# A change to a kernel

A Trainium2 kernel in raw Bass. Each change is traced through the code before it is run; then its result is given, and at the end why.

## The inputs

The reference program's inputs, by name, type and shape:

~~~text
x: float32 [8, 512, 256]
ctx_1024: float32 [8, 1601, 256]
L0_attn_Wq: float32 [256, 256]
L0_attn_bq: float32 [256]
L0_attn_Wk: float32 [256, 256]
L0_attn_bk: float32 [256]
L0_attn_Wv: float32 [256, 256]
L0_attn_bv: float32 [256]
L0_attn_Wo: float32 [256, 256]
L0_attn_bo: float32 [256]
L0_attn_rel_k: float32 [41, 16]
L0_attn_rel_v: float32 [41, 16]
L0_xattn_wq: float32 [256, 1024]
L0_xattn_wk: float32 [256, 1024]
L0_xattn_wv: float32 [256, 1024]
L0_xattn_wo: float32 [1024, 256]
L0_xattn_bo: float32 [256]
L0_xattn_w1: float32 [256, 1024]
L0_xattn_b1: float32 [1024]
L0_xattn_w2: float32 [1024, 256]
L0_xattn_b2: float32 [256]
L0_xattn_ln1_g: float32 [256]
L0_xattn_ln1_b: float32 [256]
L0_xattn_ln2_g: float32 [256]
L0_xattn_ln2_b: float32 [256]
L0_ffn_w_gate: float32 [704, 256]
L0_ffn_w_up: float32 [704, 256]
L0_ffn_w_down: float32 [256, 704]
~~~

## The kernel

This version passes the check below. Parts that the changes do not touch are left out, as marked.

~~~python
import numpy as np
NB, S, E, H, HD = 8, 512, 256, 16, 16
T = S // 128
MAX_REL = 20
VD = HD + 1
EV = H * VD
BAND = 2 * MAX_REL
NREL = BAND + 1
PAD = MAX_REL
ROW = PAD + S + PAD
WIN = 128 + BAND
FAR = 128 + MAX_REL
NFAR = S - FAR
WP = WIN + NFAR
SKEW = WIN + 1
REGION = 128 * SKEW
CTX = 1601
# ... lines 18 to 20 left out
INNER = XH * XD
NM = INNER // 128
MLP = 1024
NF = MLP // 128
FF = 704
NFF = (FF + 127) // 128
FLAST = FF - (NFF - 1) * 128
QB = 16
EPS = 1e-5
HG = 4
NG = H // HG
GR = 88
NGR = FF // GR
BIG = 3.0e38
BINADE, TO_ROUND = 0x40800000, 0x0B400000
ROUND = 1.5 * 2.0 ** 22
UNDER = 2.0 ** -24 - 1.0
# ... lines 38 to 44 stand in the diff
STORES = 2 * PARTS + 16
PASSES = 2
CSTEPS = PASSES * CT
HALF = INNER // PASSES
MP = NM // PASSES
# ... lines 50 to 59 left out
LOADS_K = ((0, 3), (3, 6), (6, 8))
OWN = {"dve_start": 60, "dve_prep": 8, "dve_norm": 2, "dve_scale": 1, "dve_attn": 8, "dve_tail": 63,
       "pool_tail": 4}
def build(nc, bass, mybir, d, out):
# ... lines 64 to 68 left out
    with ctx:
        def sb(name, shape, dt=f32):
            return ctx.enter_context(nc.sbuf_tensor(name, shape, dt))
        starts = []
        def sem(name, start=1):
            made = ctx.enter_context(nc.semaphore(name))
            starts.append((made, start))
            return made
        wq_s, wk_s = sb("wq_s", [128, 2, E]), sb("wk_s", [128, 2, E])
        wv_s, wo_s = sb("wv_s", [128, 2, E]), sb("wo_s", [128, 2, E])
        cwq, cwk, cwv = sb("cwq", [128, 2, INNER]), sb("cwk", [128, 2, INNER]), sb("cwv", [128, 2, INNER])
# ... lines 80 to 82 left out
        cols = sb("cols", [128, 22])
        C_G1, C_B1, C_G2, C_B2, C_FAR = 12, 14, 16, 18, 20
# ... lines 85 to 90 left out
        wgT, wuT, wdT = sb("wgT", [128, 2, FF]), sb("wuT", [128, 2, FF]), sb("wdT", [128, NFF, E])
        zeros = sb("zeros", [128, 512], bf16)
        xin = sb("xin", [128, T, E])
        M = sb("M", [128, NM, E])
# ... lines 95 to 103 left out
        arena = sb("arena", [128, ARENA])
        used = [0]
        def carve(n, shape, at=None):
            lo = used[0] if at is None else at
            used[0] = lo + n
            assert used[0] <= ARENA, used[0]
            v = arena[:, lo:lo + n]
            if len(shape) == 2:
                return v.rearrange("p (a b) -> p a b", a=shape[0])
            if len(shape) == 3:
                return v.rearrange("p (a b c) -> p a b c", a=shape[0], b=shape[1])
            return v
# ... lines 116 to 122 left out
        far_at = used[0]
        Kfar = carve(H * NFAR // 2, (H * NFAR // 2,)).bitcast(bf16).rearrange("p (h s) -> p h s", h=H)
        band_at = used[0]
        Pband = carve(T * H * BAND, (T, H, BAND))
        only_attn = band_at + T * H * NREL + T * H
# ... lines 128 to 137 left out
        ctx_at = used[0]
# ... lines 139 to 145 left out
        xnT, xn = carve(1024, (2, 512)), carve(1024, (T, E))
        assert used[0] <= H * S // 2 + H * 64
        QT, KT = (carve(1024, (2, S), ot_at + 1024 * i) for i in range(2))
# ... lines 149 to 151 left out
        Rb = carve(T * H * NREL, (T, H, NREL), band_at)
# ... lines 153 to 159 left out
        assert used[0] <= only_attn
        zf = carve(1024, (T, E), vcur_at)
        xq = zf
        gs = carve(2 * FF, (2, FF), only_attn)
        xqT = carve(1024, (2, 512))
        qv, qe = (carve(2 * FF, (2, FF)) for _ in range(2))
        gt_at = used[0]
        used[0] += 2 * 2 * FF
        qc = carve(2 * FF, (2, FF))
# ... lines 169 to 184 stand in the diff
        bias_scr, prob_scr, q_scr, k_scr, far_scr = d["bias_scr"], d["prob_scr"], d["q_scr"], d["k_scr"], d["far_scr"]
        waits_alone = sem("waits_alone")
        consts_loaded = sem("consts_loaded")
        attn_w_loaded = sem("attn_w_loaded")
        ctx_w_loaded = sem("ctx_w_loaded")
        ffn_w_loaded = sem("ffn_w_loaded")
        zeros_stored = sem("zeros_stored")
        setup_pool = sem("setup_pool")
        tables_ready = sem("tables_ready")
# ... lines 194 to 210 left out
        x_loaded = sem("x_loaded")
# ... lines 212 to 219 left out
        v_ready = sem("v_ready")
        vcur_ready = sem("vcur_ready")
        vcur_moved = sem("vcur_moved")
        r_psum = sem("r_psum")
        r_act = sem("r_act")
# ... lines 225 to 231 stand in the diff
        ct_psum = sem("ct_psum")
        ct_ready = sem("ct_ready")
        ck_psum = sem("ck_psum")
# ... lines 235 to 241 left out
        gt_act = sem("gt_act")
        gt_dve = sem("gt_dve")
        kvt_psum = sem("kvt_psum")
        kvt_ready = sem("kvt_ready")
        m_psum = sem("m_psum")
        m_act = sem("m_act")
# ... lines 248 to 250 left out
        part2_ready = sem("part2_ready")
        far_stored = sem("far_stored")
        parts_stored = sem("parts_stored")
        k_loaded = sem("k_loaded")
        q_loaded = [sem(f"q_loaded{g}") for g in range(NG)]
        scores_ready = sem("scores_ready")
        scores_biased = sem("scores_biased")
        margins_zero = sem("margins_zero")
        far_ready = sem("far_ready")
        far_part = sem("far_part")
# ... lines 261 to 304 left out
        quant_out = sem("quant_out", 3)
        qwT_psum = sem("qwT_psum")
        qwT_ready = sem("qwT_ready")
# ... lines 308 to 317 left out
        class Steps:
# ... lines 319 to 325 left out
            def close(self):
                assert self.n == OWN[self.name], (self.name, self.n)
# ... lines 328 to 333 left out
        def norm_stats(eng, st, srcs, var, lo=0, have_stats=False):
            hi = lo + len(srcs)
# ... lines 336 to 344 left out
        def norm_apply(eng, srcs, outs, done, inv, turn, lo=0):
# ... lines 346 to 348 left out
        def quant_scale(eng, st, X, p, parts, n, k, divide=True):
            nb = n // QB
            eng.wait_ge(quant_out, k + 2)
            st(eng.tensor_reduce(am[0:parts, p, 0:nb], X.rearrange("p (b c) -> p b c", c=QB), AX.X, ALU.max,
                                 apply_absolute_value=True))
            eng.wait_ge(st.sem, st.all())
            st(eng.tensor_scalar(qsc[0:parts, p, 0:nb], am[0:parts, p, 0:nb], 1.0 / 6.0, 1e-12, ALU.mult, ALU.max))
            eng.wait_ge(st.sem, st.all())
            st(eng.reciprocal(qrc[0:parts, p, 0:nb], qsc[0:parts, p, 0:nb]))
            eng.wait_ge(st.sem, st.all())
            under = eng.tensor_scalar(qrc[0:parts, p, 0:nb], qrc[0:parts, p, 0:nb], UNDER, None, ALU.mult)
            if not divide:
                under.then_inc(quant_s, 1)
                return
            st(under)
            eng.wait_ge(st.sem, st.all())
            quant_divide(eng, X, p, parts, n)
# ... lines 366 to 369 left out
        def quant_round(eng, st, p, parts, n, k):
            v, e, q = qv[0:parts, p, 0:n], qe[0:parts, p, 0:n], qc[0:parts, p, 0:n]
            eng.wait_ge(quant_v, k + 2)
            st(eng.tensor_scalar(e.bitcast(i32), v.bitcast(i32), BINADE, TO_ROUND, ALU.bitwise_and, ALU.bitwise_or))
            eng.wait_ge(st.sem, st.all())
            st(eng.scalar_tensor_tensor(v, e, ROUND, v, ALU.max, ALU.add))
            eng.wait_ge(st.sem, st.all())
            eng.scalar_tensor_tensor(q, e, ROUND, v, ALU.max, ALU.subtract).then_inc(quant_c, 1)
        def quant_finish(eng, X, p, parts, n, k):
            eng.wait_ge(quant_c, k + 2)
            eng.sem_inc(waits_alone, 1)
            eng.tensor_tensor(X.rearrange("p (b c) -> p b c", c=QB), qc[0:parts, p, 0:n].rearrange("p (b c) -> p b c", c=QB),
                              bcast(qsc[0:parts, p, 0:n // QB], QB), ALU.mult).then_inc(quant_out, 1)
        wjobs = [("g", GR, 2 * E, i) for i in range(NGR // 2)] + [("u", GR, 2 * E, i) for i in range(NGR // 2)] \
            + [("d", 128, FF, i) for i in range(2)]
        NQ0 = len(wjobs)
# ... lines 386 to 389 left out
        def wsrc(kind, i):
            if kind == "d":
# ... lines 392 to 397 stand in the diff
            return CLAST if i == CT - 1 else 128
        def cstep(nb, i):
            n = CSTEPS * nb + i + 2
            return max(n, 1) if isinstance(n, int) else n
        def ctile(nb, i):
            n = CT * nb + i + 2
            return max(n, 1) if isinstance(n, int) else n
        def all_slots(slot, nb):
            for i in range(FIRST, CSTEPS):
                slot(nb, i)
        with nc.Block() as first:
            @first.sync
            def _(sp):
# ... lines 411 to 414 left out
        def _(sp):
            for dst, src in ((ident, "ident"), (mass_mask, "mass_mask"), (pair_mask, "pair_mask"), (pack, "pack"),
                             (rows, "rows"), (cols, "cols"), (bdk, "bdk"), (bdv, "bdv"), (bdr, "bdr")):
# ... lines 418 to 434 stand in the diff
                        src = d["ctx"][ds(nb, 1), lo * 128:hi * 128, :].rearrange("o (k p) e -> p (o k) e", p=128)
                        sp.dma_start(cn[:, lo:hi, :], src).then_inc(ctx_loaded[k], 16)
                    else:
                        src = d["ctx"][ds(nb, 1), lo * 128:CTX, :].rearrange("o p e -> (o p) e")
                        sp.dma_start(cn[0:CLAST, lo, :], src).then_inc(ctx_loaded[k], 16)
            def load_x(nb):
                sp.wait_ge(y2_res, T * nb + 1)
                sp.sem_inc(waits_alone, 1)
                sp.dma_start(xin[:], d["x"][ds(nb, 1)].rearrange("o (t p) e -> p (o t) e", p=128)).then_inc(x_loaded, 16)
# ... lines 444 to 446 left out
            def heads_out(dst, slot, c):
                return dst[slot * HD:(slot + 1) * HD, c * HC:(c + 1) * HC, :].rearrange("d h s -> h d s")
            def store_eb(nb, t, g):
                sp.wait_ge(eb_ready, NG * (T * nb + t) + g + 2)
                sp.sem_inc(waits_alone, 1)
                sp.dma_start(bias_scr[t, g * HG:(g + 1) * HG].rearrange("h (p r) -> p h r", r=SKEW)[:, :, BAND:BAND + 128],
                             Eb[:, eb_slot(t, g), :, :]).then_inc(eb_stored[g], 16)
            def load_window(nb, t, g):
                m = (nb * T + t) * NG + g
                if t or g > 1:
                    sp.wait_ge(scores_biased, (m - 1) * HG + 1)
# ... lines 458 to 468 stand in the diff
                load_window(nb, 0, g)
            def prepare(nb):
                sp.wait_ge(part1_ready, 2 * nb + 2)
                sp.sem_inc(waits_alone, 1)
                sp.wait_ge(part2_ready, 2 * nb + 2)
                sp.sem_inc(waits_alone, 1)
                for i in range(PARTS):
                    for c in range(2):
                        sp.dma_start(heads_out(k_scr, i, c), kparts[:, i, c, :]).then_inc(parts_stored, 16)
                sp.wait_ge(far_ready, 3 * (nb + 1) + 1)
                sp.sem_inc(waits_alone, 1)
                sp.wait_ge(far_part, 2 * (nb + 1) + 1)
# ... lines 481 to 487 stand in the diff
                            for c in range(2):
                                sp.dma_start(heads_out(q_scr, slot, c), qparts[:, part, c, :]).then_inc(parts_stored, 16)
# ... lines 490 to 505 stand in the diff
                sp.sem_inc(waits_alone, 1)
                for lo, hi in LOADS_K:
                    sp.dma_start(Kp[lo * HD:hi * HD, :, :], k_scr[0:(hi - lo) * HD]).then_inc(k_loaded, 16)
                for g in range(NG):
# ... lines 510 to 518 stand in the diff
            store_eb(0, 0, 2)
            store_eb(0, 0, 3)
            with sp.Fori(0, NB) as b:
# ... lines 522 to 526 left out
                def load_band(t, g):
                    sp.wait_ge(p_stored[g % 2], 16 * ((b * T + t) * 2 + g // 2 + 1) + 1)
                    sp.sem_inc(waits_alone, 1)
                    sp.dma_start(Pband[:, t, g * HG:(g + 1) * HG, :],
                                 prob_scr[t, g * HG:(g + 1) * HG, :].rearrange("h (p r) -> p h r", r=SKEW)[:, :, 0:BAND]).then_inc(band_loaded[t], 16)
# ... lines 532 to 565 left out
                store_out(2)
                first_window(b + 1, 1, quant_c)
# ... lines 568 to 591 stand in the diff
                    n, p = crows(i), i % 2
                    root(pool, crs[0:n, p:p + 1], c_var, c_rstd, ctile(nb, i) - 1)
# ... lines 594 to 596 left out
            def add_bo(nb):
                pool.wait_ge(xn_ready, T * (nb + 1) + 1)
                pool.sem_inc(waits_alone, 1)
                pool.tensor_tensor(xin[:], xin[:], rows[:, V_BO:V_BO + 1, :].broadcast_to([128, T, E]), ALU.add)\
                    .then_inc(xb_ready, 1)
            def far_edge(nb, t, g):
# ... lines 603 to 608 stand in the diff
                pool.tensor_tensor(Eb[:, eb_slot(t, g), :, :], tail_mask[:].unsqueeze(1).broadcast_to([128, HG, 128]),
                                   bcast(Rb[:, t, g * HG:(g + 1) * HG, BAND], 128), ALU.mult).then_inc(eb_ready, 1)
            def key_rest(nb):
                pool.wait_ge(far_ready, 3 * nb + 2)
                pool.sem_inc(waits_alone, 1)
                pool.wait_ge(part0_ready, 2 * nb + 2)
                pool.sem_inc(waits_alone, 1)
                pool.tensor_tensor(Krest[:], KT[:], kparts[:, 0], ALU.subtract).then_inc(rest_ready, 1)
# ... lines 617 to 623 stand in the diff
                pool.tensor_tensor(Qrest, QT[:], qparts[:, 0], ALU.subtract).then_inc(rest_ready, 1)
            def last_part(nb, i):
                parts, rest = ((kparts, Krest), (qparts, Qrest))[i]
                pool.wait_ge(part1_ready, 2 * nb + i + 2)
                pool.sem_inc(waits_alone, 1)
                pool.tensor_tensor(parts[:, 2], rest, parts[:, 1], ALU.subtract).then_inc(part2_ready, 1)
            def last_far(nb):
                pool.wait_ge(far_part, 2 * nb + 3)
# ... lines 632 to 638 stand in the diff
                pool.memset(Wn[:, g * HG:(g + 1) * HG, WIN:WP], 0.0).then_inc(margins_zero, 1)
            def pads(nb):
                pool.wait_ge(far_stored, 16 * 2 * PARTS * (nb + 1) + 1)
                pool.sem_inc(waits_alone, 1)
                pool.memset(P[:, :, 0:PAD], 0.0).then_inc(setup_pool, 1)
                pool.memset(P[:, :, PAD + S:ROW], 0.0).then_inc(setup_pool, 1)
            def values(nb):
                pool.wait_ge(v_ready, 2 * (nb + 1) + 1)
                pool.sem_inc(waits_alone, 1)
                pool.memset(Vcur[:, :, :, HD:VD].rearrange("p t h o -> p (t h) o"), 1.0).then_inc(vcur_ready, 1)
                pool.tensor_copy(Vcur[:, 0, :, 0:HD], V[:, 0, :].rearrange("p (h d) -> p h d", d=HD)).then_inc(vcur_ready, 1)
# ... lines 650 to 667 stand in the diff
            with pool.Fori(0, NB) as b:
                def slots(at):
                    for s in SLOTS_AT[at]:
                        slot(b + 1, s)
                def edge_mass(t, g):
# ... lines 673 to 680 left out
                    pool.tensor_tensor(prod[:], P[:, (g % 2) * HG:(g % 2 + 1) * HG, t * 128 + BAND:t * 128 + BAND + 128],
                                       mass_mask[:].unsqueeze(1).broadcast_to([128, HG, 128]), ALU.mult).then_inc(mass_mul, 1)
# ... lines 683 to 763 left out
        def _(act):
            def evac_g(nb, p):
                act.wait_ge(cg_done, cstep(nb, (p + 1) * CT - 1))
                act.activation(Gs[:, p * MP:p * MP + 2, :].rearrange("p a b -> p (a b)"), bank(4), ACT.Copy).then_inc(g_act, 1)
            def slot(nb, s):
                j = s + 3
                if 0 <= j < CSTEPS:
# ... lines 771 to 773 left out
                    act.activation(kns[0:n, j % 4, :], bank(6, parts=n), ACT.Copy).then_inc(kc_ready, 1)
                i = s + 4
                if 0 <= i < CT:
                    n = crows(i)
                    act.wait_ge(ct_psum, ctile(nb, i))
                    act.activation(cnT[:, i, :, 0:n], bank(7, 0, 256).rearrange("p (c t) -> p c t", c=2)[:, :, 0:n], ACT.Copy)\
# ... lines 780 to 785 left out
                if s == CT:
                    evac_g(nb, 0)
# ... lines 788 to 794 stand in the diff
                    act.activation(M[:, 2 * j:2 * j + 2, :].rearrange("p a b -> p (a b)"), bank(MBANKS[j]), ACT.Copy)\
                        .then_inc(m_act, 1)
            def copy_xn(nb):
                act.wait_ge(xnT_psum, nb + 2)
                for c in range(2):
                    act.activation(xnT[:, c, :], bank(2 + c), ACT.Copy).then_inc(xnT_ready, 1)
            def copy_key(nb):
                for c in range(2):
                    act.wait_ge(k_psum, 2 * nb + c + 2)
                    act.activation(KT[:, c, :], bank(2 + c), ACT.Identity, bias=cols[:, 2 + c:3 + c]).then_inc(kT_ready, 1)
            def key_part0(nb):
                act.wait_ge(kT_ready, 2 * (nb + 1) + 1)
# ... lines 807 to 819 stand in the diff
                    act.activation(QT[:, c, :], bank(6 + c), ACT.Identity, bias=cols[:, c:c + 1]).then_inc(qT_ready, 1)
            def query_part0(nb):
                act.wait_ge(qT_ready, 2 * (nb + 1) + 1)
                act.activation(qparts[:, 0], QT[:], ACT.Copy).then_inc(part0_ready, 1)
            def query_part1(nb):
                act.wait_ge(rest_ready, 2 * nb + 3)
                act.activation(qparts[:, 1], Qrest, ACT.Copy).then_inc(part1_ready, 1)
            def copy_v(nb):
                for j in range(2):
                    act.wait_ge(v_psum, 2 * nb + j + 2)
                    act.activation(V[:, 2 * j:2 * j + 2, :].rearrange("p a b -> p (a b)"), bank(4 + j), ACT.Copy)\
                        .then_inc(v_ready, 1)
            def copy_r(nb, t):
                for c in range(2):
# ... lines 834 to 861 stand in the diff
                        slot(b + 1, s)
                def exps(t, h):
# ... lines 864 to 870 left out
                    if t == 0 and h == 0:
                        act.wait_ge(setup_pool, START_MEMSETS + 2 * (b + 1) + 1)
# ... lines 873 to 951 left out
                def copy_hq(t):
# ... lines 953 to 957 left out
                    act.activation(hqT[0:FLAST, t % 2, 5, :], bank(7, 128, 256, FLAST), ACT.Copy).then_inc(ht_ready, 1)
# ... lines 959 to 965 left out
                copy_m(b + 1)
                copy_query(b + 1)
                copy_xq(0)
                query_part0(b + 1)
                silu(0)
                query_part1(b + 1)
# ... lines 972 to 988 stand in the diff
        @block.vector
        def _(dve):
            st = Steps(dve_start, "dve_start")
            dve.wait_ge(consts_loaded, 16 * 11 + 1)
            dve.sem_inc(waits_alone, 1)
            dve.tensor_tensor(cols[:, C_FAR:C_FAR + 1], cols[:, C_FAR:C_FAR + 1], cols[:, C_FAR + 1:C_FAR + 2], ALU.subtract)\
                .then_inc(tables_ready, 1)
            o = HC * NREL
            dve.tensor_tensor(bdk[:], bdk[:], rel0[:, 0:o], ALU.subtract).then_inc(tables_ready, 1)
            dve.tensor_tensor(bdv[:].rearrange("p a b -> p (a b)"), bdv[:].rearrange("p a b -> p (a b)"),
                              rel0[:, o:o + 5 * 4 * VD], ALU.subtract).then_inc(tables_ready, 1)
            o += 5 * 4 * VD
            dve.tensor_tensor(bdr[:], bdr[:], rel0[0:16, o:o + EV], ALU.subtract).then_inc(tables_ready, 1)
# ... lines 1002 to 1034 stand in the diff
                dve.sem_inc(waits_alone, 1)
                norm_stats(dve, st, [xin[:, t, :] for t in range(T)], x_var)
                norm_apply(dve, [xin[:, t, :] for t in range(T)], [xn[:, t, :] for t in range(T)], xn_ready, x_rstd, nb + 1)
                st.close()
            def evac_g(nb, p):
                dve.wait_ge(cg_done, cstep(nb, (p + 1) * CT - 1))
                dve.tensor_copy(Gs[:, p * MP + 2:p * MP + 4, :].rearrange("p a b -> p (a b)"), bank(5)).then_inc(g_dve, 1)
            def slot(nb, s):
# ... lines 1043 to 1081 left out
                    dve.tensor_tensor(k, k, bcast(crn[0:n, j % 2, :], XD), ALU.mult).then_inc(cs_ready, 1)
                if s == CT:
                    evac_g(nb, 0)
# ... lines 1085 to 1091 stand in the diff
                    dve.tensor_tensor(KVT[:, 4 * j:4 * j + 4, :], bank(4 + j).rearrange("p (a b) -> p a b", a=4),
# ... lines 1093 to 1104 stand in the diff
                dve.tensor_tensor(yout[:, t, :], x2[:, t, :], bank(t % 2, 0, E), ALU.add).then_inc(out_ready, 1)
            def batch(b):
                def slots(at):
                    for s in SLOTS_AT[at]:
                        slot(b + 1, s)
                def bias(t, h):
# ... lines 1111 to 1113 left out
                    at = NFAR + ((g % 2) * HG + j) * WP + PAD - t * 128
# ... lines 1115 to 1302 left out
            with dve.Fori(0, NB - 1) as b:
# ... lines 1304 to 1306 left out
            add_out(NB - 1, 2)
            add_out(NB - 1, 3)
        @block.tensor
        def _(pe):
            def mm(o, l, r, start, stop, **kw):
# ... lines 1312 to 1338 stand in the diff
                    i, p, n = j % CT, j // CT, crows(j % CT)
                    pe.wait_ge(ct_ready, ctile(nb, i))
                    pe.wait_ge(kc_ready, cstep(nb, j - 1))
                    for c in range(2):
                        ins = mm(bank(6, parts=n), cnT[:, i, c, 0:n], cwk[:, c, p * HALF:(p + 1) * HALF], c == 0, c == 1)
# ... lines 1344 to 1365 left out
            def transpose_g(nb):
                pe.wait_ge(g_act, PASSES * (nb + 1) + 1)
                pe.wait_ge(g_dve, PASSES * (nb + 1) + 1)
                for c in range(2):
                    for m in range(NM):
                        i = tr(bank(4 + 2 * c + m // 4, (m % 4) * 128, (m % 4 + 1) * 128), Gs[:, m, c * 128:(c + 1) * 128])
                        if m % 4 == 3:
                            i.then_inc(gt_psum, 1)
            def key_values(nb):
                pe.wait_ge(gt_act, 2 * (nb + 1) + 1)
# ... lines 1376 to 1382 stand in the diff
            def context_out(nb):
                pe.wait_ge(kT_ready, 2 * (nb + 1) + 1)
                pe.wait_ge(kvt_ready, 2 * (nb + 1) + 1)
                for m in range(NM):
                    i = mm(bank(MBANKS[m // 2], (m % 2) * E, (m % 2 + 1) * E), KVT[:, m, :], cwo[:, m, :], True, True)
                    if m % 2:
                        i.then_inc(m_psum, 1)
            def transpose_x(nb):
                for t in range(T):
                    pe.wait_ge(xn_ready, T * nb + t + 2)
                    for c in range(2):
                        i = tr(bank(2 + c, t * 128, t * 128 + 128), xn[:, t, c * 128:(c + 1) * 128])
                i.then_inc(xnT_psum, 1)
            def project_key(nb):
                pe.wait_ge(xnT_ready, 2 * (nb + 1) + 1)
                for q in range(2):
                    for c in range(2):
# ... lines 1400 to 1413 stand in the diff
                               c == 0, c == 1)
                    if t % 2:
                        i.then_inc(v_psum, 1)
            def relative(nb, t):
                if t:
                    pe.wait_ge(r_act, 2 * (T * nb + t) + 1)
                else:
# ... lines 1421 to 1436 stand in the diff
                        slot(b + 1, s)
                pe.wait_ge(out_ready, T * b + 1)
                pe.sem_inc(waits_alone, 1)
                pe.wait_ge(r_act, 2 * T * (b + 1) + 1)
                pe.wait_ge(k_loaded, 16 * 2 * len(LOADS_K) * (b + 1) + 1)
                def scores(t, h):
                    g, j = divmod(h, HG)
                    u = (b * T + t) * H + h
                    near = min(t * 128 + FAR, S)
# ... lines 1446 to 1670 left out
def _arrange(inputs):
# ... lines 1672 to 1705 left out
    rel0 = np.zeros((128, TAB0), f)
# ... lines 1707 to 1711 left out
    rel0[:, o + m + EV:o + m + EV + E] = np.tile(rv[0], H)
# ... lines 1713 to 1722 left out
def kernel(**inputs):
# ... lines 1724 to 1732 left out
    d["q_scr"] = nc.dram_tensor("q_scr", [len(SLOTS_Q) * HD, H, S], mybir.dt.bfloat16, kind="Internal").ap()
    d["k_scr"] = nc.dram_tensor("k_scr", [PARTS * HD, H, S], mybir.dt.bfloat16, kind="Internal").ap()
    d["far_scr"] = nc.dram_tensor("far_scr", [PARTS * HD, H, NFAR], mybir.dt.bfloat16, kind="Internal").ap()
# ... lines 1736 to 1739 left out
~~~

## The check

Each version is built for the chip and then run in the instruction-level simulator with its race detector on. The run must end, and the outputs must be finite and agree with the reference within bounds. A version can fail by a data race, a semaphore race, a deadlock, NaN or inf, wrong values, a read of memory that it has not written, or a refusal by the build. The simulator fills memory that was never written with NaN and refuses most reads of bytes that still belong to an earlier tile. The race detector takes semaphore waits and drains, with what follows from them, as order. Queue order serves between TensorE's matmuls and transposes, except in the row-tile case below; on another engine it does not order a compute instruction's write after an earlier compute instruction's read, whatever the distance. It also counts as data races, when nothing orders them, two engines on one PSUM bank and 32-partition quadrant, reads included; two matmuls from different row tiles of one tiling mode into one bank and quadrant; and two Pool instructions in which different Q7 cores both read or both write the same 16 partitions, the cores being counted from each operand's start partition. A wait on an engine's compute instruction covers its earlier compute instructions. Most reads of SBUF or PSUM bytes last written under another tensor's name are refused, padding included.

## Change 1, to the kernel above

~~~diff
--- before.py
+++ after.py
@@ -38,7 +38,7 @@
 ARENA = 26976
 HC = H // 2
 TAB0 = HC * NREL + 5 * 4 * VD + EV + 2 * E
-START_MEMSETS = 3
+START_MEMSETS = 2
 PARTS = 3
 TBANKS = (4, 5, 7, 5)
 DVE_EVAC = 1
@@ -169,16 +169,29 @@
         hqT = carve(2 * NFF * 128, (2, NFF, 128))
         x2 = carve(1024, (T, E))
         yout = x2
-        GT = [carve(1024, (NM, 128), gt_at), xn.rearrange("p t e -> p (t e)").rearrange("p (m c) -> p m c", c=128)]
-        KfarT = carve(2 * NFAR, (2, NFAR), gt_at + 1024)
-        farparts = [carve(NFAR, (NFAR,), at).bitcast(bf16).rearrange("p (c s) -> p c s", c=2)
-                    for at in (used[0], used[0] + NFAR, far_at)]
-        assert 1024 + 4 * NFAR <= 4 * FF
-        raw_wg = carve(NGR * E, (NGR, E), H * SKEW)
-        raw_wu = carve(NGR * E, (NGR, E))
-        raw_wd = carve(2 * FF, (2, FF))
-        qw = carve(2 * FF, (2, FF))
-        rel0 = carve(TAB0, (TAB0,))
+        GT0 = carve(1024, (NM, 128), gt_at)
+        gt_first = [GT0, carve(1024, (NM, 128), gt_at + 1024)]
+        gt_later = [GT0, xn.rearrange("p t e -> p (t e)").rearrange("p (m c) -> p m c", c=128)]
+        def far_buffers(at):
+            keys = carve(2 * NFAR, (2, NFAR), at)
+            parts = [carve(NFAR, (NFAR,), lo).bitcast(bf16).rearrange("p (c s) -> p c s", c=2)
+                     for lo in (at + 2 * NFAR, at + 3 * NFAR, far_at)]
+            return keys, parts
+        far_first, far_later = far_buffers(far_at + NFAR), far_buffers(gt_at + 1024)
+        assert 1024 + 4 * NFAR <= 4 * FF and far_at + 5 * NFAR <= band_at
+        def is_first(nb):
+            return isinstance(nb, int) and nb == 0
+        def gt_of(nb):
+            return gt_first if is_first(nb) else gt_later
+        def far_of(nb):
+            return far_first if is_first(nb) else far_later
+        raw_wg = carve(NGR * E, (NGR, E), only_attn)
+        raw_wu = carve(NGR * E, (NGR, E), gt_at)
+        raw_wd = carve(2 * FF, (2, FF), gt_at + 6 * FF)
+        scratch = M[:].rearrange("p m e -> p (m e)")
+        qw = scratch[:, 0:2 * FF].rearrange("p (a b) -> p a b", a=2)
+        rel0 = scratch[:, 0:TAB0]
+        assert only_attn + NGR * E <= ctx_at + FF and NGR * E <= 4 * FF and TAB0 <= NM * E
         PS = ctx.enter_context(nc.psum_tensor("PS", [128, 8 * 512], f32))
         def bank(i, lo=0, hi=512, parts=128):
             return PS[0:parts, i * 512 + lo:i * 512 + hi]
@@ -225,7 +238,7 @@
         eb_ready = sem("eb_ready")
         eb_stored = [sem(f"eb_stored{g}") for g in range(NG)]
         xb_ready = sem("xb_ready")
-        bias_stored = sem("bias_stored")
+        bias_stored = [sem(f"bias_stored{t}") for t in range(T)]
         ctx_loaded = [sem(f"ctx_loaded{k}") for k in range(len(LOADS))]
         cz_ready = sem("cz_ready")
         caff_ready = sem("caff_ready")
@@ -392,6 +405,11 @@
                 return raw_wd[:, i, :]
             return (raw_wg if kind == "g" else raw_wu)[0:GR, 2 * i:2 * i + 2, :].rearrange("p a b -> p (a b)")
         AHEAD = HG
+        def store_band(eng, nb, t):
+            eng.wait_ge(r_act, 2 * (T * nb + t + 1) + 1)
+            eng.sem_inc(waits_alone, 1)
+            eng.dma_start(bias_scr[t].rearrange("h (p r) -> p h r", r=SKEW)[:, :, 0:BAND],
+                          Rb[:, t, :, 0:BAND]).then_inc(bias_stored[t], 16)
         def eb_slot(t, g):
             return 2 + g % 2 if t else g
         def crows(i):
@@ -418,17 +436,17 @@
                 sp.dma_start(dst[:], d[src]).then_inc(consts_loaded, 16)
             sp.dma_start(rel0, d["rel0"]).then_inc(consts_loaded, 16)
             sp.dma_start(tail_mask[:], d["tail_mask"]).then_inc(consts_loaded, 16)
+            sp.dma_start(xin[:], d["x"][0].rearrange("(t p) e -> p t e", p=128)).then_inc(x_loaded, 16)
+            for dst, src in ((wq_s, "wq"), (wk_s, "wk"), (wv_s, "wv"), (wo_s, "wo")):
+                sp.dma_start(dst[:], d[src]).then_inc(attn_w_loaded, 16)
             for dst, src in ((raw_wg[0:GR], "w_gate"), (raw_wu[0:GR], "w_up"), (raw_wd[:], "w_down")):
                 sp.dma_start(dst, d[src]).then_inc(ffn_w_loaded, 16)
-            for dst, src in ((wq_s, "wq"), (wk_s, "wk"), (wv_s, "wv"), (wo_s, "wo")):
-                sp.dma_start(dst[:], d[src]).then_inc(attn_w_loaded, 16)
             for dst, src in ((cwk, "cwk"), (cwv, "cwv"), (cwo, "cwo"), (cwq, "cwq"), (w1, "w1"), (w2, "w2")):
                 sp.dma_start(dst[:], d[src]).then_inc(ctx_w_loaded, 16)
             sp.wait_ge(setup_pool, START_MEMSETS + 1)
             for t in range(T):
                 sp.dma_start(bias_scr[t].rearrange("h (p r) -> p h r", r=SKEW),
-                             arena[:, 0:H * SKEW].rearrange("p (h r) -> p h r", r=SKEW)).then_inc(zeros_stored, 16)
-            sp.wait_ge(zeros_stored, 16 * T + 1)
+                             zeros[:, 0:2 * SKEW].bitcast(f32).unsqueeze(1).broadcast_to([128, H, SKEW])).then_inc(zeros_stored, 16)
             def load_ctx(nb):
                 for k, (lo, hi) in enumerate(LOADS):
                     if hi < CT:
@@ -458,11 +476,13 @@
                     sp.sem_inc(waits_alone, 1)
                 sp.wait_ge(eb_stored[g], 16 * (T * nb + t + 1) + 1)
                 sp.sem_inc(waits_alone, 1)
+                sp.wait_ge(bias_stored[t], 16 * (nb + 1) + 1)
+                sp.sem_inc(waits_alone, 1)
                 sp.dma_start(Wn[:, (g % 2) * HG:(g % 2 + 1) * HG, 0:WIN],
                              bias_scr[t, g * HG:(g + 1) * HG, 0:128 * WIN]
                              .rearrange("h (p r) -> p h r", r=WIN)).then_inc(win_loaded[g % 2], 16)
             def first_window(nb, g, done):
-                sp.wait_ge(bias_stored, 16 * T * (nb + 1) + 1)
+                sp.wait_ge(m_act, 4 * (nb + 1) + 1)
                 sp.sem_inc(waits_alone, 1)
                 sp.wait_ge(done, NQ0 + nb * QPB + 1)
                 sp.sem_inc(waits_alone, 1)
@@ -481,7 +501,7 @@
                 sp.sem_inc(waits_alone, 1)
                 for i in range(PARTS):
                     for c in range(2):
-                        sp.dma_start(heads_out(far_scr, i, c), farparts[i][:, c, :]).then_inc(far_stored, 16)
+                        sp.dma_start(heads_out(far_scr, i, c), far_of(nb)[1][i][:, c, :]).then_inc(far_stored, 16)
                 def store_q(part):
                     for slot in range(len(SLOTS_Q)):
                         if SLOTS_Q[slot] == part:
@@ -490,16 +510,24 @@
                 sp.wait_ge(part0_ready, 2 * (nb + 1) + 1)
                 sp.sem_inc(waits_alone, 1)
                 store_q(0)
-                sp.wait_ge(far_stored, 16 * 2 * PARTS * (nb + 1) + 1)
-                sp.sem_inc(waits_alone, 1)
-                for lo, hi in LOADS_K:
-                    sp.dma_start(Kfar[lo * HD:hi * HD, :, :], far_scr[0:(hi - lo) * HD]).then_inc(k_loaded, 16)
+                def load_far():
+                    sp.wait_ge(far_stored, 16 * 2 * PARTS * (nb + 1) + 1)
+                    sp.sem_inc(waits_alone, 1)
+                    for lo, hi in LOADS_K:
+                        sp.dma_start(Kfar[lo * HD:hi * HD, :, :], far_scr[0:(hi - lo) * HD]).then_inc(k_loaded, 16)
+                if not is_first(nb):
+                    load_far()
                 sp.wait_ge(part1_ready, 2 * (nb + 1) + 1)
                 sp.sem_inc(waits_alone, 1)
                 store_q(1)
                 sp.wait_ge(part2_ready, 2 * (nb + 1) + 1)
                 sp.sem_inc(waits_alone, 1)
                 store_q(2)
+                if is_first(nb):
+                    sp.wait_ge(qwT_ready, 2 * NQ0 + 1)
+                    load_ctx(0)
+                    load_far()
+                    sp.wait_ge(zeros_stored, 16 * T + 1)
                 sp.wait_ge(parts_stored, 16 * STORES * (nb + 1) + 1)
                 sp.sem_inc(waits_alone, 1)
                 sp.wait_ge(v_psum, 2 * (nb + 1) + 1)
@@ -510,9 +538,6 @@
                     load_q(nb, 0, g)
                 store_eb(nb, 0, 0)
                 store_eb(nb, 0, 1)
-            sp.wait_ge(qwT_ready, 2 * NQ0 + 1)
-            sp.dma_start(xin[:], d["x"][0].rearrange("(t p) e -> p t e", p=128)).then_inc(x_loaded, 16)
-            load_ctx(0)
             prepare(0)
             first_window(0, 0, quant_v)
             first_window(0, 1, quant_c)
@@ -568,24 +593,20 @@
                 store_eb(b + 1, 0, 2)
                 store_eb(b + 1, 0, 3)
                 store_out(3)
+                store_band(sp, b + 1, 2)
+                store_band(sp, b + 1, 3)
             sp.wait_ge(out_stored, 16 * T * NB + 1)
             sp.wait_ge(k_loaded, 16 * 2 * len(LOADS_K) * (NB + 1) + 1)
             for k in range(2):
                 sp.wait_ge(win_loaded[k], 16 * (T * 2 * NB + 1) + 1)
             for g in range(NG):
                 sp.wait_ge(q_loaded[g], 16 * (T * NB + 1) + 1)
+            for t in range(T):
+                sp.wait_ge(bias_stored[t], 16 * (NB + 1) + 1)
         @block.gpsimd
         def _(pool):
             pool.memset(mhalf[:], -0.5).then_inc(setup_pool, 1)
             pool.memset(zeros[:], 0.0).then_inc(setup_pool, 1)
-            pool.memset(arena[:, 0:H * SKEW], 0.0).then_inc(setup_pool, 1)
-            pool.wait_ge(consts_loaded, 16 * 11 + 1)
-            for k, (kind, parts, n, i) in enumerate(wjobs):
-                if k >= 2:
-                    pool.wait_ge(qwT_psum, k)
-                    pool.sem_inc(waits_alone, 1)
-                quant_finish(pool, qw[0:parts, k % 2, 0:n], k % 2, parts, n, k)
-            pool.wait_ge(tables_ready, 7)
             def slot(nb, s):
                 i = s - FIRST
                 if i < CT:
@@ -603,6 +624,8 @@
                 if t == 0 and g == 0:
                     pool.wait_ge(r_act, 2 * T * (nb + 1) + 1)
                     pool.sem_inc(waits_alone, 1)
+                    pool.wait_ge(part2_ready, 2 * (nb + 1) + 1)
+                    pool.sem_inc(waits_alone, 1)
                 if t:
                     pool.wait_ge(eb_stored[(g + 2) % NG], 16 * (T * nb + t + (1 if g >= 2 else 0)) + 1)
                     pool.sem_inc(waits_alone, 1)
@@ -617,7 +640,7 @@
             def far_rest(nb):
                 pool.wait_ge(far_part, 2 * nb + 2)
                 pool.sem_inc(waits_alone, 1)
-                pool.tensor_tensor(KfarT, KfarT, farparts[0], ALU.subtract).then_inc(far_ready, 1)
+                pool.tensor_tensor(far_of(nb)[0], far_of(nb)[0], far_of(nb)[1][0], ALU.subtract).then_inc(far_ready, 1)
             def query_rest(nb):
                 pool.wait_ge(part0_ready, 2 * nb + 3)
                 pool.sem_inc(waits_alone, 1)
@@ -632,7 +655,7 @@
                 pool.sem_inc(waits_alone, 1)
                 pool.wait_ge(m2_psum, T * nb + 1)
                 pool.sem_inc(waits_alone, 1)
-                pool.tensor_tensor(farparts[2], KfarT, farparts[1], ALU.subtract).then_inc(far_ready, 1)
+                pool.tensor_tensor(far_of(nb)[1][2], far_of(nb)[0], far_of(nb)[1][1], ALU.subtract).then_inc(far_ready, 1)
             def margins(g):
                 if g == 0:
                     pool.memset(Wz[:, 0:NFAR], 0.0).then_inc(margins_zero, 1)
@@ -650,18 +673,35 @@
                 for t in range(1, T):
                     pool.tensor_tensor(Vcur[:, t, :, 0:HD], V[:, t, :].rearrange("p (h d) -> p h d", d=HD),
                                        rows[:, V_EDGE, :].rearrange("p (h d) -> p h d", d=HD), ALU.add).then_inc(vcur_ready, 1)
-            all_slots(slot, 0)
+            def finish_w(k):
+                kind, parts, n, i = wjobs[k]
+                if k >= 2:
+                    pool.wait_ge(qwT_psum, k)
+                    pool.sem_inc(waits_alone, 1)
+                quant_finish(pool, qw[0:parts, k % 2, 0:n], k % 2, parts, n, k)
+            pool.wait_ge(consts_loaded, 16 * 11 + 1)
+            pool.wait_ge(setup_pool, START_MEMSETS + 1)
+            pool.sem_inc(waits_alone, 1)
             root(pool, rstd[:, 0:T], x_var, x_rstd, 1)
             add_bo(0)
+            pool.wait_ge(tables_ready, 7)
+            finish_w(0)
             key_rest(0)
+            finish_w(1)
             far_rest(0)
             last_part(0, 0)
+            finish_w(2)
+            query_rest(0)
             last_far(0)
-            query_rest(0)
+            finish_w(3)
             last_part(0, 1)
+            for k in range(4, NQ0):
+                finish_w(k)
             for g in range(NG):
                 far_edge(0, 0, g)
             values(0)
+            all_slots(slot, 0)
+            pool.wait_ge(m_act, 4 + 1)
             margins(0)
             margins(1)
             pads(0)
@@ -788,7 +828,7 @@
             def copy_gt(nb):
                 for c in range(2):
                     act.wait_ge(gt_psum, 4 * nb + 2 * c + 2)
-                    act.activation(GT[c][:, 0:4, :].rearrange("p a b -> p (a b)"), bank(4 + 2 * c), ACT.Copy).then_inc(gt_act, 1)
+                    act.activation(gt_of(nb)[c][:, 0:4, :].rearrange("p a b -> p (a b)"), bank(4 + 2 * c), ACT.Copy).then_inc(gt_act, 1)
             def copy_m(nb):
                 for j in range(4):
                     act.wait_ge(m_psum, 4 * nb + j + 2)
@@ -807,13 +847,13 @@
                 act.activation(kparts[:, 0], KT[:], ACT.Copy).then_inc(part0_ready, 1)
             def far_part0(nb):
                 act.wait_ge(far_ready, 3 * nb + 2)
-                act.activation(farparts[0], KfarT, ACT.Copy).then_inc(far_part, 1)
+                act.activation(far_of(nb)[1][0], far_of(nb)[0], ACT.Copy).then_inc(far_part, 1)
             def key_part1(nb):
                 act.wait_ge(rest_ready, 2 * nb + 2)
                 act.activation(kparts[:, 1], Krest[:], ACT.Copy).then_inc(part1_ready, 1)
             def far_part1(nb):
                 act.wait_ge(far_ready, 3 * nb + 3)
-                act.activation(farparts[1], KfarT, ACT.Copy).then_inc(far_part, 1)
+                act.activation(far_of(nb)[1][1], far_of(nb)[0], ACT.Copy).then_inc(far_part, 1)
             def copy_query(nb):
                 for c in range(2):
                     act.wait_ge(q_psum, 2 * nb + c + 2)
@@ -834,28 +874,25 @@
                     act.wait_ge(r_psum, 8 * nb + 2 * t + c + 2)
                     act.activation(Rb[:, t, c * HC:(c + 1) * HC, :].rearrange("p h r -> p (h r)"),
                                    bank(6 + c, 0, HC * NREL), ACT.Copy).then_inc(r_act, 1)
-            def store_band(nb, t):
-                act.wait_ge(r_act, 2 * (T * nb + t + 1) + 1)
-                act.dma_start(bias_scr[t].rearrange("h (p r) -> p h r", r=SKEW)[:, :, 0:BAND],
-                              Rb[:, t, :, 0:BAND]).then_inc(bias_stored, 16)
-            all_slots(slot, 0)
-            evac_g(0, 1)
             copy_xn(0)
             copy_key(0)
-            copy_gt(0)
             key_part0(0)
             far_part0(0)
+            copy_query(0)
+            query_part0(0)
             key_part1(0)
             far_part1(0)
-            copy_m(0)
-            copy_query(0)
-            query_part0(0)
             copy_v(0)
             query_part1(0)
             for t in range(T):
                 copy_r(0, t)
+            act.wait_ge(zeros_stored, 16 * T + 1)
             for t in range(T):
-                store_band(0, t)
+                store_band(act, 0, t)
+            all_slots(slot, 0)
+            evac_g(0, 1)
+            copy_gt(0)
+            copy_m(0)
             with act.Fori(0, NB) as b:
                 def slots(at):
                     for s in SLOTS_AT[at]:
@@ -972,17 +1009,15 @@
                 copy_v(b + 1)
                 copy_r(b + 1, 0)
                 silu(1)
-                store_band(b + 1, 0)
+                store_band(act, b + 1, 0)
                 copy_r(b + 1, 1)
                 copy_xq(1)
                 silu(2)
-                store_band(b + 1, 1)
+                store_band(act, b + 1, 1)
                 copy_r(b + 1, 2)
                 silu(3)
-                store_band(b + 1, 2)
                 copy_r(b + 1, 3)
                 copy_hq(0)
-                store_band(b + 1, 3)
                 copy_hq(1)
                 copy_hq(2)
                 copy_hq(3)
@@ -1002,33 +1037,6 @@
             dve.tensor_tensor(rows[:, V_EDGE, :], rows[:, V_EDGE, :], rel0[:, o + EV:o + EV + E], ALU.subtract)\
                 .then_inc(tables_ready, 1)
             dve.tensor_tensor(rows[:, V_BV, :], rows[:, V_BV, :], rel0[:, o + EV:o + EV + E], ALU.add).then_inc(tables_ready, 1)
-            dve.wait_ge(ffn_w_loaded, 16 * 3 + 1)
-            def wcopy(k):
-                kind, parts, n, i = wjobs[k]
-                dve.wait_ge(qwT_psum, k + 2)
-                if kind == "d":
-                    src = PS[:, 0:1024].rearrange("p (c r) -> p c r", r=128)
-                    dve.tensor_copy(wdT[:, 0:5, i * 128:(i + 1) * 128], src[:, 0:5, :]).then_inc(qwT_ready, 1)
-                    dve.tensor_copy(wdT[0:FLAST, 5, i * 128:(i + 1) * 128], src[0:FLAST, 5, :]).then_inc(qwT_ready, 1)
-                else:
-                    dst = wgT if kind == "g" else wuT
-                    src = PS[:, 0:1024].rearrange("p (a c r) -> p a c r", a=2, c=4)
-                    for a in range(2):
-                        dve.tensor_copy(dst[:, :, (2 * i + a) * GR:(2 * i + a + 1) * GR], src[:, a, 0:2, 0:GR]).then_inc(qwT_ready, 1)
-            for k, (kind, parts, n, i) in enumerate(wjobs):
-                quant_scale(dve, st, wsrc(kind, i), k % 2, parts, n, k)
-                if k:
-                    _, pp, nn, _ = wjobs[k - 1]
-                    quant_round(dve, st, (k - 1) % 2, pp, nn, k - 1)
-                if k >= 2:
-                    wcopy(k - 2)
-            k = len(wjobs)
-            quant_round(dve, st, (k - 1) % 2, wjobs[-1][1], wjobs[-1][2], k - 1)
-            wcopy(k - 2)
-            wcopy(k - 1)
-            st.close()
-            dve.wait_ge(tables_ready, 7)
-            dve.wait_ge(zeros_stored, 16 * T + 1)
             def norm_x(nb):
                 st = Steps(dve_prep, "dve_prep", nb)
                 dve.wait_ge(x_loaded, 16 * (nb + 1) + 1)
@@ -1085,7 +1093,7 @@
             def copy_gt(nb):
                 for c in range(2):
                     dve.wait_ge(gt_psum, 4 * nb + 2 * c + 3)
-                    dve.tensor_copy(GT[c][:, 4:8, :].rearrange("p a b -> p (a b)"), bank(5 + 2 * c)).then_inc(gt_dve, 1)
+                    dve.tensor_copy(gt_of(nb)[c][:, 4:8, :].rearrange("p a b -> p (a b)"), bank(5 + 2 * c)).then_inc(gt_dve, 1)
             def mask_kv(nb):
                 for j in range(2):
                     dve.wait_ge(kvt_psum, 2 * nb + j + 2)
@@ -1093,12 +1101,38 @@
                                       pair_mask[:].unsqueeze(1).broadcast_to([128, 4, 128]), ALU.mult).then_inc(kvt_ready, 1)
             def far_keys(nb):
                 dve.wait_ge(kT_ready, 2 * (nb + 1) + 1)
-                dve.tensor_scalar(KfarT, KT[:, :, FAR:S], cols[:, C_FAR:C_FAR + 1], None, ALU.add).then_inc(far_ready, 1)
+                dve.tensor_scalar(far_of(nb)[0], KT[:, :, FAR:S], cols[:, C_FAR:C_FAR + 1], None, ALU.add).then_inc(far_ready, 1)
+            norm_x(0)
+            dve.wait_ge(ffn_w_loaded, 16 * 3 + 1)
+            def wcopy(k):
+                kind, parts, n, i = wjobs[k]
+                dve.wait_ge(qwT_psum, k + 2)
+                if kind == "d":
+                    src = PS[:, 0:1024].rearrange("p (c r) -> p c r", r=128)
+                    dve.tensor_copy(wdT[:, 0:5, i * 128:(i + 1) * 128], src[:, 0:5, :]).then_inc(qwT_ready, 1)
+                    dve.tensor_copy(wdT[0:FLAST, 5, i * 128:(i + 1) * 128], src[0:FLAST, 5, :]).then_inc(qwT_ready, 1)
+                else:
+                    dst = wgT if kind == "g" else wuT
+                    src = PS[:, 0:1024].rearrange("p (a c r) -> p a c r", a=2, c=4)
+                    for a in range(2):
+                        dve.tensor_copy(dst[:, :, (2 * i + a) * GR:(2 * i + a + 1) * GR], src[:, a, 0:2, 0:GR]).then_inc(qwT_ready, 1)
+            for k, (kind, parts, n, i) in enumerate(wjobs):
+                quant_scale(dve, st, wsrc(kind, i), k % 2, parts, n, k)
+                if k:
+                    _, pp, nn, _ = wjobs[k - 1]
+                    quant_round(dve, st, (k - 1) % 2, pp, nn, k - 1)
+                if k >= 2:
+                    wcopy(k - 2)
+                if k == 1:
+                    far_keys(0)
+            k = len(wjobs)
+            quant_round(dve, st, (k - 1) % 2, wjobs[-1][1], wjobs[-1][2], k - 1)
+            wcopy(k - 2)
+            wcopy(k - 1)
+            st.close()
             all_slots(slot, 0)
             evac_g(0, 1)
-            norm_x(0)
             copy_gt(0)
-            far_keys(0)
             mask_kv(0)
             def add_out(b, t):
                 dve.wait_ge(dn_psum, T * b + t + 2)
@@ -1312,27 +1346,6 @@
                 return pe.matmul(o, l, r, start=start, stop=stop, **kw)
             def tr(o, i):
                 return pe.transpose(o, i, ident[0:i.shape[0], 0:i.shape[0]])
-            pe.wait_ge(consts_loaded, 16 * 11 + 1)
-            pe.sem_inc(waits_alone, 1)
-            for k, (kind, parts, n, i) in enumerate(wjobs):
-                pe.wait_ge(quant_out, 2 + k + 2)
-                if k:
-                    pe.wait_ge(qwT_ready, 2 * k + 1)
-                if kind == "d":
-                    for c in range(NFF):
-                        w = min(128, FF - c * 128)
-                        last = tr(PS[0:w, c * 128:c * 128 + 128], qw[:, k % 2, c * 128:c * 128 + w])
-                else:
-                    for a in range(2):
-                        for c in range(2):
-                            last = tr(bank(a, c * 128, c * 128 + GR), qw[0:GR, k % 2, (2 * a + c) * 128:(2 * a + c + 1) * 128])
-                last.then_inc(qwT_psum, 1)
-            pe.wait_ge(qwT_ready, 2 * NQ0 + 1)
-            pe.wait_ge(attn_w_loaded, 16 * 4 + 1)
-            pe.wait_ge(ctx_w_loaded, 16 * 6 + 1)
-            pe.wait_ge(tables_ready, 7)
-            pe.wait_ge(setup_pool, START_MEMSETS + 1)
-            pe.wait_ge(zeros_stored, 16 * T + 1)
             def slot(nb, s):
                 j = s + 3
                 if 0 <= j < CSTEPS:
@@ -1376,7 +1389,7 @@
                 pe.wait_ge(gt_dve, 2 * (nb + 1) + 1)
                 for m in range(NM):
                     for c in range(2):
-                        i = mm(bank(4 + m // 4, (m % 4) * 128, (m % 4 + 1) * 128), cwv[:, c, m * 128:(m + 1) * 128], GT[c][:, m, :],
+                        i = mm(bank(4 + m // 4, (m % 4) * 128, (m % 4 + 1) * 128), cwv[:, c, m * 128:(m + 1) * 128], gt_of(nb)[c][:, m, :],
                                c == 0, c == 1)
                     if m % 4 == 3:
                         i.then_inc(kvt_psum, 1)
@@ -1400,14 +1413,16 @@
                         i = mm(bank(2 + q), wk_s[:, c, q * 128:(q + 1) * 128], xnT[:, c, :], c == 0, c == 1)
                     i.then_inc(k_psum, 1)
             def project_query(nb):
-                pe.wait_ge(gt_act, 2 * (nb + 1) + 1)
-                pe.wait_ge(gt_dve, 2 * (nb + 1) + 1)
+                if not is_first(nb):
+                    pe.wait_ge(gt_act, 2 * (nb + 1) + 1)
+                    pe.wait_ge(gt_dve, 2 * (nb + 1) + 1)
                 for q in range(2):
                     for c in range(2):
                         i = mm(bank(6 + q), wq_s[:, c, q * 128:(q + 1) * 128], xnT[:, c, :], c == 0, c == 1)
                     i.then_inc(q_psum, 1)
             def project_v(nb):
-                pe.wait_ge(m_act, 4 * (nb + 1) + 1)
+                if not is_first(nb):
+                    pe.wait_ge(m_act, 4 * (nb + 1) + 1)
                 for t in range(T):
                     for c in range(2):
                         i = mm(bank(4 + t // 2, (t % 2) * E, (t % 2 + 1) * E), xnT[:, c, t * 128:(t + 1) * 128], wv_s[:, c, :],
@@ -1421,16 +1436,44 @@
                     pe.wait_ge(qT_ready, 2 * (nb + 1) + 1)
                 for c in range(2):
                     mm(bank(6 + c, 0, HC * NREL), QT[:, c, t * 128:(t + 1) * 128], bdk[:], True, True).then_inc(r_psum, 1)
-            all_slots(slot, 0)
+            def transpose_w(k):
+                kind, parts, n, i = wjobs[k]
+                pe.wait_ge(quant_out, 2 + k + 2)
+                if k:
+                    pe.wait_ge(qwT_ready, 2 * k + 1)
+                if kind == "d":
+                    for c in range(NFF):
+                        w = min(128, FF - c * 128)
+                        last = tr(PS[0:w, c * 128:c * 128 + 128], qw[:, k % 2, c * 128:c * 128 + w])
+                else:
+                    for a in range(2):
+                        for c in range(2):
+                            last = tr(bank(a, c * 128, c * 128 + GR), qw[0:GR, k % 2, (2 * a + c) * 128:(2 * a + c + 1) * 128])
+                last.then_inc(qwT_psum, 1)
+            pe.wait_ge(consts_loaded, 16 * 11 + 1)
+            pe.sem_inc(waits_alone, 1)
+            pe.wait_ge(attn_w_loaded, 16 * 4 + 1)
+            pe.wait_ge(tables_ready, 7)
+            pe.wait_ge(setup_pool, START_MEMSETS + 1)
             transpose_x(0)
             project_key(0)
+            transpose_w(0)
+            project_query(0)
+            transpose_w(1)
+            project_v(0)
+            transpose_w(2)
+            for t in range(T):
+                relative(0, t)
+                transpose_w(3 + t)
+            for k in range(3 + T, NQ0):
+                transpose_w(k)
+            pe.wait_ge(ctx_w_loaded, 16 * 6 + 1)
+            pe.wait_ge(r_act, 2 * T + 1)
+            pe.wait_ge(v_ready, 2 + 1)
+            all_slots(slot, 0)
             transpose_g(0)
             key_values(0)
             context_out(0)
-            project_query(0)
-            project_v(0)
-            for t in range(T):
-                relative(0, t)
             with pe.Fori(0, NB) as b:
                 def slots(at):
                     for s in SLOTS_AT[at]:
~~~

### Trace

1. Hunks in order.
- `START_MEMSETS` goes 3 to 2.
- `GT`, `KfarT` and `farparts` become `gt_of(nb)` and `far_of(nb)`, with separate first-batch addresses. `raw_wg/wu/wd` move; `qw` and `rel0` become views of `M`.
- `bias_stored` becomes four semaphores, and `store_band` takes an engine.
- sync: x and the attention weights load earlier; zeros come from the `zeros` tensor; `load_window` waits `bias_stored[t]`; `first_window` waits `m_act`; `prepare(0)` holds `load_ctx(0)` and a late `load_far`; bands 2 and 3 are stored by sync.
- gpsimd: the arena memset goes; weight jobs interleave with key/query splitting; slots come after `values(0)`; `far_edge` waits `part2_ready`.
- scalar: QKV comes before context.
- vector: `norm_x(0)` comes first; `far_keys(0)` sits inside the weight loop.
- tensor: `transpose_w` interleaves with projections on banks 2 to 7; context comes last.

2. Memset count. Two increments remain, for `mhalf` and `zeros`, so the start value 1 gives 3. Waits at `START_MEMSETS + 1` = 3 agree. `pads(0)` adds two, and exps waits 2+2+1 = 5. The count closes.

3. Zero source. SKEW = 169, so `zeros[:, 0:2 * SKEW]` is 338 bf16, or 169 f32, inside 512 bf16. The broadcast is [128,16,169], matching the destination. A repeating source is allowed; the Trainium skill's DMA page only forbids repeated destinations. Sync waits `setup_pool` first. The four `bias_scr` fills end before band stores by scalar's `zeros_stored` wait at 65, and before `store_eb` by the same wait in `prepare(0)`.

4. `M` as scratch. TAB0 = 328+340+272+512 = 1452, and `qw` needs 1408; `M` holds NM*256. The vector engine makes six `tables_ready` increments, reaching 7. Gpsimd waits 7 before `finish_w(0)`, so no `qw` write meets a `rel0` read. All later uses carry the name `M`. `copy_m(0)` follows `m_psum`, which tensor signals after all its `qw` transposes. Closed.

5. Arena addresses. With FF = 704: gs is at only_attn+0..1408, xqT to 2432, qv to 3840, qe to 5248 = gt_at. `raw_wg` takes 2048 from only_attn, below qv. `raw_wu` takes gt_at..+2048, below qc at +2816. `raw_wd` sits at gt_at+4224, after qc ends. The jobs' own quantising buffers are disjoint from the raw weights. First-batch far buffers run far_at..+1820, and Kfar spans 2912, so they end below band_at. `GT` first ends gt_at+2048. No printed buffer meets another.

6. Does `load_far` overwrite far data still being stored? It waits `far_stored` at 16*6+1 = 97, and the six stores follow `far_ready` 4 and `far_part` 3. All readers of the far keys precede those values. Ordered.

7. First-batch start chain. Vector: `norm_x(0)` needs x (17) and `x_rstd` from gpsimd's root, which comes before gpsimd's `tables_ready` wait. `add_bo(0)` waits `xn_ready` 5. Tensor transposes x and projects key; scalar copies the key without waiting on any weight job. At k=1 vector waits `kT_ready` 3 in `far_keys(0)`, which is supplied. The removed self-wait on tables matters for `cols[C_FAR]`: `kT_ready` descends from tensor's own `tables_ready` 7 wait, so the read is covered.

8. Weight pipeline. `quant_out` starts at 3. k=0: scale waits 2. k=1: scale waits 3, then round(0) gives `quant_c` 2, and `finish_w(0)` gives `quant_out` 4, which both scale(2) and `transpose_w(0)` await. `key_rest(0)` needs `far_ready` 2 and `part0_ready` 2, both free of later jobs. `finish_w(1)` needs `quant_c` 3, from round(1) at k=2.
Scalar's `copy_query(0)` needs `project_query(0)`, right after `transpose_w(0)`; then `key_part1(0)` frees `last_part(0, 0)`. `finish_w(2)` needs `qwT_psum` 2 and `quant_c` 4. No cycle.

9. Middle and end. `query_rest(0)` needs `part0_ready` 3, given before `key_part1`. `last_far(0)` needs `far_part` 3, from `far_part1`, which waits `far_ready` 3 from `far_rest(0)`. `project_v(0)` follows `transpose_w(1)`, supplying `copy_v`; `query_part1` uses `rest_ready` 3; then `last_part(0, 1)`. `relative(0, 1)` waits `r_act` 3, after `transpose_w(3)`, which needs `finish_w(3)`, already before `last_part(0, 1)`. Last: k=9, `quant_out` 13, `qwT_psum` 11, `qwT_ready` 21. The interleaving ends.

10. PSUM. Weights use banks 0,1; x and key 2,3; query and relative 6,7; values 4,5. Before context tensor waits `r_act` 9 and `v_ready` 3, freeing 4 to 7 and, through scalar's earlier copies, 2 and 3. The removed tensor wait on `qwT_ready` 21 leaves the last bank 0/1 copy: sync's `load_ctx(0)` waits 21, and context work needs that load. Closed.

11. Per-tile bias stores. Each semaphore gets 1+NB stores, and the final wait 16*(NB+1)+1 agrees. Could `load_band` overwrite Rb during its store? Pband t=2 covers words 1280..1920, touching Rb tiles 1 and 2 (656..1968). Sync has already waited `bias_stored[1]` and `[2]` in `load_window` before P for tile 2 exists. For t=3, 1920..2560 touches 2 and 3, equally waited. The first store on scalar and the next on sync are separated by that wait.

12. `far_edge` waits `part2_ready` at 2*(nb+1)+1, gpsimd's own increments. In the prologue both `last_part` calls precede it (3). The loop body's order is left out, so it stays open there.

13. Reordered lifetime: Q/K stores may be in flight while context runs. `load_ctx(0)` is issued before the `parts_stored` wait, and `project_v(0)` no longer implies `m_act`, so Kp and Kfar loads may run beside Gs, KVT and GT writes. GT's second half leaves xn and goes to gt_at+1024. Windows, margins and pads wait `m_act`. Addresses of Gs, KVT, Kp, kparts and qparts are left out; no printed overlap exists.

14. Does the loop branch correctly? `is_first` is true only for the int 0; `b + 1` takes the old buffers, with the old waits. sync's `first_window(b+1)` waits `m_act` 4*(b+2)+1, produced by `copy_m(b + 1)`. Sound.

15. Weighing: counts, banks, addresses and dependencies close. The riskiest new access is the Kfar load over first-batch far buffers, closed by `far_stored`. Residual risk lies in the unseen overlaps of step 13. The forecast is a pass.

Verdict before the run: it passes the check (chance of passing: 72 in 100).

### Result

The version failed with a data race.

~~~text
PsumBankConflict: PSUM bank conflict (core 0): Activation READ(PS) and the earlier PE WRITE(PS) both use PSUM bank 2, partitions 0-31, and nothing orders them: the earlier instruction is PE instruction #309 and engine Activation is only synchronized with PE instructions through #296.
Prior Instruction I-7144 :  PE Matmult out=[dt.float32@PS_set+1172:[[4096, 128], [1, 364]]] in=[dt.bfloat16@arena_set+19288:[[53952, 128], [1, 364]], dt.bfloat16@arena_set+8448:[[53952, 128], [1, 128]]] start_tensor_calc=True stop_tensor_calc=True tile_size=(128, 128) tile_position=(0, 0)  update:S[scores_ready]++1
Current Instruction I-2234 : ACT Activation wait:S[m_psum]>=2 out=[dt.float32@M_set:[[2048, 128], [1, 512]]] in=[dt.float32@PS_set+1024:[[4096, 128], [1, 512]], 0, 1, 0] func=ActivationFunctionType.Copy  update:S[m_act]++1
~~~

## Trying a fix

Scalar's `m_psum` >= 2 copy is `copy_m(0)` at j = 0. It reads `PS` from 1024, bank 2. Tensor's earlier write at 1172 = 1024 + 148 is a far score in bank 2: 364 = 512 - 148 columns, signalling `scores_ready`. `project_v(0)` used to wait for `m_act` 5 after `context_out(0)`. The change moves it before the context work and skips that wait through `is_first`, so no wait printed on tensor covers `copy_m(0)`: `r_act` and `v_ready` precede `context_out(0)`, and `k_loaded` does not follow from `m_act`. Tensor needs all four copies before its first score. One wait after `context_out(0)` supplies that; restoring it inside `project_v(0)` would deadlock. The other skipped wait, in `project_query(0)`, guards no earlier reader: banks 6 and 7 are still unused there.

~~~diff
--- before.py
+++ after.py
@@ -1475,4 +1475,5 @@
             key_values(0)
             context_out(0)
+            pe.wait_ge(m_act, 4 + 1)
             with pe.Fori(0, NB) as b:
                 def slots(at):
~~~

`m_act` starts at 1 and `copy_m(0)` adds four, so 5 covers every copy. Scalar reaches them with only `m_psum`, already signalled by tensor, so no cycle arises. Later increments follow `m_psum` from inside the loop and so come after this wait. Batches from 1 on keep the wait in `project_v`. The remaining risk is a later race on left-out lines that this first message hid; the accesses up to the copy had already run without a report. Chance of passing: 84 in 100.

The patched version passed the check.

The run confirms that waiting for `m_act` 5 before `pe.Fori` clears the reported conflict; the patched version was not run on a chip. It cures the fault: the four reads finish before any score. The sentence that tensor needs all four copies before its first score is stricter than the rule: each copy has only to come before the next write into its own bank, and the reported pair needs only the copy of bank 2. `MBANKS` is on a left-out line, so one wait for all four is the safe choice. It gives up only the overlap of tensor's loop instructions with `copy_m(0)`, and keeps the new prologue order. The loop entry, beside the `r_act` wait, would also serve. No run tested the other hunks alone.

## Why change 1 failed

The deciding rule is that two engines may not touch one PSUM bank and 32-partition quadrant unordered, reads included; the check states it. Before the change `project_v(0)` came after `context_out(0)` and its `m_act` wait held tensor out of the loop. The Trainium skill's PSUM page reports a hardware error with wrong read data; a score landing first would also overwrite what M should receive. A run on the chip can therefore give wrong results (not run).

The trace in hindsight. Step 10 went wrong. It says "Before context tensor waits `r_act` 9 and `v_ready` 3" and writes "Closed". That covers the banks entering the context and leaves out the banks leaving it. The order of `copy_m(0)` before the loop's PSUM writes had to be checked too.

Step 13 came close: "`project_v(0)` no longer implies `m_act`". It followed that only into SBUF.

Asking which tensor wait covers `m_act` after `context_out(0)` would have shown none in the printed lines: the loop entry prints `out_ready`, `r_act` and `k_loaded`, and `first_window`'s `m_act` wait is on sync, issued after the K loads. `context_out`'s `kT_ready` wait also hinted that banks 2 and 3, which `copy_key` reads, were among its targets.

Step 14's "old waits" hold for `b + 1`, where `project_v` still waits; they say nothing of the prologue's exit. Step 15 repeats step 10's error when it says that banks close.

Step 5's last sentence is also false as written, though it is not the cause: `raw_wu` and `gt_first` both take gt_at..+2048, `raw_wg` lies over `gs` and part of `xqT`, and the first-batch far buffers lie inside `Kfar`. These pairs are kept apart by order in time, not by address.

To carry over. When a reorder makes another stage the last PSUM writer before a loop, check that the evacuation of that stage's banks is ordered before the next writes into them, especially where the change also makes the old wait conditional or moves it earlier.
